# A change to a kernel

A Trainium2 kernel in Tile. Each change is traced through the code before it is run; then its result is given, and at the end why.

## The inputs

From the reference program:

~~~python
kernel_name = 'mk_conv_preact_d4_conv_nchw128_c5f77c'
~~~

The reference program's inputs, by name, type and shape:

~~~text
x: float32 [8, 128, 56, 56]
L0_conv_W_qkv: float32 [128, 384]
L0_conv_b_qkv: float32 [384]
L0_conv_lepe_w: float32 [128, 1, 3, 3]
L0_conv_lepe_b: float32 [128]
L0_conv_W_o: float32 [128, 128]
L0_conv_b_o: float32 [128]
L1_conv_gamma: float32 [128]
L1_conv_beta: float32 [128]
L1_conv_w_in: float32 [256, 128]
L1_conv_b_in: float32 [256]
L1_conv_w_ih: float32 [512, 256]
L1_conv_b_ih: float32 [512]
L1_conv_w_hh: float32 [512, 512]
L1_conv_b_hh: float32 [512]
L1_conv_w_out: float32 [128, 512]
L1_conv_b_out: float32 [128]
L2_conv_w3: float32 [128, 128, 3, 3]
L2_conv_w1: float32 [128, 128]
L2_conv_b: float32 [128, 128]
L3_conv_w1: float32 [128, 128, 3, 3]
L3_conv_w2: float32 [128, 128, 3, 3]
L3_conv_gamma1: float32 [128]
L3_conv_beta1: float32 [128]
L3_conv_mean1: float32 [128]
L3_conv_var1: float32 [128]
L3_conv_gamma2: float32 [128]
L3_conv_beta2: float32 [128]
L3_conv_mean2: float32 [128]
L3_conv_var2: float32 [128]
~~~

## The kernel

This version passes the check below. Parts that the changes do not touch are left out, as marked.

~~~python
import itertools
from contextlib import ExitStack
import numpy as np
import concourse.bass as bass
import concourse.tile as tile
from concourse import mybir
from concourse._compat import with_exitstack
F32 = mybir.dt.float32
I32 = mybir.dt.int32
U32 = mybir.dt.uint32
AF = mybir.ActivationFunctionType
ALU = mybir.AluOpType
AX = mybir.AxisListType
PSUM = bass.MemoryType.PSUM
P = 128
B = 8
HW = 56
NPX = HW * HW
NW = 7
WS = 8
NWIN = NW * NW
WPX = WS * WS
BLK = NW * WPX
NBLK = NPX // BLK
TOPK = 4
QSCALE = 128.0 ** -0.5
RIN, RH = 256, 512
# ... lines 28 to 30 left out
NCH = 21
TC = 150
LEAD = NCH * TC - NPX
WARM = 64
CL = P // 4
SEAM = 4e-6
@with_exitstack
def conv_stack_kernel(ctx: ExitStack, tc: tile.TileContext, a: dict, out: bass.AP):
    nc = tc.nc
    const = ctx.enter_context(tc.tile_pool(name="const", bufs=1))
    xpool = ctx.enter_context(tc.tile_pool(name="x", bufs=1))
    small = ctx.enter_context(tc.tile_pool(name="small", bufs=2))
    dram = ctx.enter_context(tc.tile_pool(name="dram", bufs=1, space=bass.MemoryType.DRAM))
    X = xpool.tile([P, B, NPX], F32, name="X")
    xkeep = dram.tile([B, P, NPX], F32, name="xkeep")
    def load_const(name, shape, pool=None):
        t = (pool or const).tile(shape, F32, name=f"c_{name}", tag=f"c_{name}")
        nc.scalar.dma_start(t, a[name])
        return t
    for b in range(2):
        nc.sync.dma_start(X[:, b, :], a["x"][b])
    gavg = load_const("gavg", [P, P])
    for b in range(2, B):
        nc.sync.dma_start(X[:, b, :], a["x"][b])
# ... lines 55 to 57 left out
    def inv_std(var, n, name):
        sd = small.tile([P, n], F32, name=f"sd_{name}", tag=f"sd{n}")
        nc.scalar.activation(sd, var, AF.Sqrt, bias=eps)
        r = small.tile([P, n], F32, name=f"r_{name}", tag=f"r{n}")
        nc.vector.reciprocal(r, sd)
        return sd, r
    def channel_stats(b, mv, name):
        st = small.tile([P, NBLK, 6], F32, name=f"st_{name}", tag="st")
        for i in range(NBLK):
            nc.vector.bn_stats(st[:, i, :], X[:, b, i * BLK : (i + 1) * BLK])
        nc.vector.bn_aggr(mv, st.rearrange("p i s -> p (i s)"))
    def group_stats(mean, var, n, psum, tag, name):
        pm = psum.tile([P, n], F32, name=f"pm_{name}", tag=tag)
        nc.tensor.matmul(pm, gavg, mean, start=True, stop=True)
        gm = small.tile([P, n], F32, name=f"gm_{name}", tag=f"gm{n}")
        nc.vector.tensor_copy(gm, pm)
        d = small.tile([P, n], F32, name=f"d_{name}", tag=f"d{n}")
        nc.vector.tensor_sub(d, mean, gm)
        e = small.tile([P, n], F32, name=f"e_{name}", tag=f"e{n}")
        nc.vector.tensor_mul(e, d, d)
        nc.vector.tensor_add(e, e, var)
        pv = psum.tile([P, n], F32, name=f"pv_{name}", tag=tag)
        nc.tensor.matmul(pv, gavg, e, start=True, stop=True)
        return gm, d, pv
    def group_norm(b, psum, tag, name, mv=None):
        if mv is None:
            mv = small.tile([P, 2], F32, name=f"mv_{name}", tag="mv")
            channel_stats(b, mv, name)
        gm, _, pv = group_stats(mv[:, 0:1], mv[:, 1:2], 1, psum, tag, name)
        _, r = inv_std(pv, 1, name)
        return gm, r
    with ExitStack() as l0:
        c0 = l0.enter_context(tc.tile_pool(name="c0", bufs=1))
# ... lines 91 to 102 stand in the diff
        wo = c0.tile([P, P], F32, name="wo")
        nc.scalar.dma_start(wo, a["L0_conv_W_o"])
        bqkv = c0.tile([P, 3], F32, name="bqkv")
        nc.scalar.dma_start(bqkv, a["L0_conv_b_qkv"].rearrange("(c p) -> p c", p=P))
        bv_row = c0.tile([P, P], F32, name="bv_row")
        nc.scalar.dma_start(
            bv_row, a["L0_conv_b_qkv"][2 * P : 3 * P].rearrange("(o c) -> o c", o=1).broadcast_to((P, P))
        )
        wlep = c0.tile([3 * CL, 3, 4, CL], F32, name="wlep")
        nc.scalar.dma_start(wlep, a["lepe_d"])
        lb = c0.tile([P, 1], F32, name="lb")
        nc.scalar.dma_start(lb, a["L0_conv_lepe_b"].rearrange("(p o) -> p o", o=1))
        bo = c0.tile([P, 1], F32, name="bo")
        nc.scalar.dma_start(bo, a["L0_conv_b_o"].rearrange("(p o) -> p o", o=1))
        bqs = c0.tile([P, 1], F32, name="bqs")
        nc.vector.tensor_scalar(bqs, bqkv[:, 0:1], QSCALE, None, ALU.mult)
        vimg = [dram.tile([P, PW, PW], F32, name=f"vimg{i}", tag=f"vimg{i}") for i in range(2)]
        vpix = [dram.tile([NWIN + 1, WPX, P], F32, name=f"vpix{i}", tag=f"vpix{i}") for i in range(2)]
        zero = c0.tile([P, 2, PW], F32, name="zero")
        nc.gpsimd.memset(zero, 0.0)
        vrow = []
        for i in range(2):
            nc.sync.dma_start(vimg[i][:, 0:PW:PW - 1, :], zero)
            t = c0.tile([P, WS, PW], F32, name=f"vrow{i}", tag=f"vrow{i}")
            nc.gpsimd.memset(t[:, :, 0:PW:PW - 1], 0.0)
            vrow.append(t)
        w3 = const.tile([3 * CL, 3, 4, CL], F32, name="w3")
        nc.scalar.dma_start(w3, a["w3_c"])
        m1 = c0.tile([P, P], F32, name="m1")
# ... lines 132 to 134 left out
        bmat = c0.tile([P, P], F32, name="bmat")
        nc.scalar.dma_start(bmat, a["L2_conv_b"])
        bsum = const.tile([P, 1], F32, name="bsum")
        nc.vector.tensor_reduce(bsum, bmat, AX.X, ALU.add)
# ... lines 139 to 144 left out
        for n in ("1", "2"):
            ga, be, me, va = (vec3(x + n) for x in ("gamma", "beta", "mean", "var"))
            _, s = inv_std(va, 1, f"l3_{n}")
            sc = const.tile([P, 1], F32, name=f"bns{n}", tag=f"bns{n}")
            nc.vector.tensor_mul(sc, s, ga)
            sh = const.tile([P, 1], F32, name=f"bnh{n}", tag=f"bnh{n}")
            nc.vector.tensor_mul(sh, me, sc)
            nc.vector.tensor_sub(sh, be, sh)
# ... lines 153 to 173 stand in the diff
                    nc.vector.bn_aggr(mv, stt.rearrange("p i s -> p (i s)"))
            def mean_mm():
# ... lines 176 to 182 stand in the diff
                st["e"] = small.tile([P, 1], F32, name=f"e0_{b}", tag="e0")
                nc.vector.tensor_mul(st["e"], d, d)
                nc.vector.tensor_add(st["e"], st["e"], mv[:, 1:2])
            def var_mm():
# ... lines 187 to 194 stand in the diff
            def normal(i):
                if i == 0:
                    invert()
                wins = slice(i * NW, (i + 1) * NW)
                nc.vector.tensor_scalar(
                    xw[:, wins, :].rearrange("p j (u v) -> p j u v", v=WS),
                    X[:, b, i * BLK : (i + 1) * BLK].rearrange("p (u j v) -> p j u v", u=WS, v=WS),
                    st["gm"], st["r"], ALU.subtract, ALU.mult,
                )
                nc.vector.tensor_reduce(xm[:, wins], xw[:, wins, :], AX.X, ALU.add)
            def keys_mm(i):
                st["pk", i] = psum(b, [P, BLK], f"pk_{b}_{i}")
                nc.tensor.matmul(
                    st["pk", i], wqkv[:, P : 2 * P], xwf[:, i * BLK : (i + 1) * BLK], start=True, stop=True
                )
            def keys_end(i):
                nc.vector.tensor_scalar(
                    kT[:, i * NW : (i + 1) * NW, :].rearrange("p w x -> p (w x)"), st["pk", i],
                    bqkv[:, 1:2], None, ALU.add,
                )
            def image_mm(i):
                st["pv", i] = psum(b, [P, BLK], f"pvt_{b}_{i}")
                nc.tensor.matmul(
                    st["pv", i], wqkv[:, 2 * P :], xwf[:, i * BLK : (i + 1) * BLK], start=True, stop=True
                )
            def image_end(i):
                t = vrow[i % 2]
                nc.scalar.activation(
                    t[:, :, 1 : 1 + HW].rearrange("p u (j v) -> p j u v", v=WS),
                    st["pv", i].rearrange("p (j u v) -> p j u v", u=WS, v=WS),
                    AF.Identity, bias=bqkv[:, 2:3],
                )
                nc.sync.dma_start(vimg[b % 2][:, 1 + i * WS : 1 + (i + 1) * WS, :], t)
            def pixels_mm(n):
                st["vp", n] = psum(b, [P, 4, P], f"pvp_{b}_{n}")
                for w in range(min(8, NWIN - 8 * n)):
                    h = (w % 2) * WPX
                    nc.tensor.matmul(
                        st["vp", n][h : h + WPX, w // 2, :], xw[:, 8 * n + w, :], wqkv[:, 2 * P :],
                        start=True, stop=True,
                    )
            def pixels_end(n):
                w0, pv = 8 * n, st["vp", n]
                t = strip.tile([P, 4, P], F32, name=f"vp_{b}_{n}", tag="vp")
                if n < NW - 1:
                    nc.vector.tensor_tensor(
                        t, pv, bv_row.rearrange("p (o c) -> p o c", o=1).broadcast_to((P, 4, P)), ALU.add
                    )
                    nc.sync.dma_start(
                        vpix[b % 2][w0 : w0 + 8].rearrange("(n h) x c -> (h x) n c", h=2), t
                    )
                else:
                    nc.vector.tensor_tensor(t[:WPX, 0, :], pv[:WPX, 0, :], bv_row[:WPX, :], ALU.add)
                    nc.sync.dma_start(vpix[b % 2][w0], t[:WPX, 0, :])
            def means_mm():
                st["pw"] = psum(b, [P, 2, NWIN], f"pw_{b}")
                for s in range(2):
                    nc.tensor.matmul(st["pw"][:, s], wqkv[:, s * P : (s + 1) * P], xm, start=True, stop=True)
            def means_end():
                st["qk"] = []
                for s, (mul, bias) in enumerate(((QSCALE / WPX, bqs), (1.0 / WPX, bqkv[:, 1:2]))):
                    t = samp.tile([P, NWIN], F32, name=f"qkw_{b}_{s}", tag=f"qkw{s}", bufs=1)
                    nc.vector.tensor_scalar(t, st["pw"][:, s], mul, bias, ALU.mult, ALU.add)
                    st["qk"].append(t)
            def route_mm():
                st["pl"] = psum(b, [NWIN, NWIN], f"pl_{b}")
                nc.tensor.matmul(st["pl"], st["qk"][0], st["qk"][1], start=True, stop=True)
            def route_end():
                logit = samp.tile([NWIN, NWIN], F32, name=f"logit_{b}", tag="logit", bufs=1)
                nc.vector.tensor_copy(logit, st["pl"])
                top = samp.tile([NWIN, 8], F32, name=f"top_{b}", tag="top", bufs=1)
                nc.vector.max(top, logit)
                topi = samp.tile([NWIN, 8], U32, name=f"topi_{b}", tag="topi", bufs=1)
                nc.vector.max_index(topi, top, logit)
                sel = samp.tile([NWIN, TOPK], I32, name=f"sel_{b}", tag="sel", bufs=1)
# ... lines 270 to 297 stand in the diff
                qs[b, i] = q
            return fill(mm, end)
        def neighbours(b, i):
            t = strip.tile([3 * CL, 4, (WS + 2) * PW], F32, name=f"v3_{b}_{i}", tag="v3", bufs=1)
            flat = vimg[b % 2].rearrange("(g c) u v -> c g (u v)", c=CL)
            for k in range(3):
                n = (WS + 2) * PW - k
                nc.sync.dma_start(
                    t[k * CL : (k + 1) * CL, :, :n], flat[:, :, i * WS * PW + k : i * WS * PW + k + n]
                )
            v3s[b, i] = t
        def depthwise(b, i):
            st = {}
            def mm():
                rows = v3s.pop((b, i)).rearrange("p g (u v) -> p g u v", v=PW)
                st["pl"] = ps_p.tile([P, WS, HW], F32, name=f"plep_{b}_{i}", tag="pp")
                for dy in range(3):
                    for g in range(4):
                        nc.tensor.matmul(
                            st["pl"][g * CL : (g + 1) * CL], wlep[:, dy, g, :], rows[:, g, dy : dy + WS, :HW],
                            start=(dy == 0), stop=(dy == 2),
                        )
# ... lines 320 to 326 stand in the diff
            nc.gpsimd.tensor_add(t, t, o[:, 1])
        def project(b, i):
            st, cols = {}, slice(i * BLK, (i + 1) * BLK)
            def mm():
                st["py"] = ps_p.tile([P, BLK], F32, name=f"py_{b}_{i}", tag="pp")
                nc.tensor.matmul(
                    st["py"], wo, lepes.pop((b, i)).rearrange("p u v -> p (u v)"), start=True, stop=True
                )
            def end():
                nc.vector.scalar_tensor_tensor(X[:, b, cols], st["py"], bo, X[:, b, cols], ALU.add, ALU.add)
                if i == 0:
                    st1[b] = small.tile([P, NBLK, 6], F32, name=f"st1_{b}", tag="st1")
                nc.vector.bn_stats(st1[b][:, i, :], X[:, b, cols])
                if i == NW - 1:
# ... lines 341 to 347 stand in the diff
            _, idx = nc.values_load_multi_w_load_instructions(
                selrs[b][0:1, w * TOPK : (w + 1) * TOPK],
                engines=[mybir.EngineType.Pool, mybir.EngineType.SP],
# ... lines 351 to 357 stand in the diff
                h = (t % 2) * WPX
                nc.sync.dma_start(
# ... lines 360 to 509 stand in the diff
        ps_1 = pre.enter_context(tc.tile_pool(name="ps_1", bufs=1, space=PSUM))
        win_t = c1.tile([P, RIN], F32, name="win_t")
        nc.sync.dma_start(win_t, a["w_in_t"])
        wih = c1.tile([P, KI, RH], F32, name="wih")
        nc.sync.dma_start(wih, a["w_ih_t"].rearrange("(k p) h -> p k h", p=P))
        whh = c1.tile([P, KH, RH], F32, name="whh")
        nc.sync.dma_start(whh, a["w_hh_t"].rearrange("(k p) h -> p k h", p=P))
        wout = c1.tile([P, KH, P], F32, name="wout")
# ... lines 518 to 531 left out
        mean = c1.tile([P, B], F32, name="mean1")
        nc.vector.tensor_copy(mean, mv1[:, :, 0])
        var = c1.tile([P, B], F32, name="var1")
        nc.vector.tensor_copy(var, mv1[:, :, 1])
        gm, d, pv = group_stats(mean, var, B, ps_1, "pa", "l1")
        sd, r = inv_std(pv, B, "l1")
# ... lines 538 to 540 left out
        nc.vector.tensor_reduce(mu, t, AX.X, ALU.add)
        nc.vector.tensor_scalar(mu, mu, 1.0 / B, None, ALU.mult)
# ... lines 543 to 545 left out
        nc.vector.tensor_mul(vr, var, r)
# ... lines 547 to 549 left out
        nc.vector.tensor_reduce(vb, vr, AX.X, ALU.add)
        nc.vector.tensor_scalar(vb, vb, 1.0 / B, None, ALU.mult)
        _, rb = inv_std(vb, 1, "l1b")
        nc.vector.tensor_mul(rb, rb, gamma)
        scl = c1.tile([P, B], F32, name="scl")
        nc.vector.tensor_scalar(scl, r, rb, None, ALU.mult)
        ctr = c1.tile([P, B], F32, name="ctr")
        nc.vector.scalar_tensor_tensor(ctr, sd, mu, gm, ALU.mult, ALU.add)
        pre.close()
        fast = ExitStack()
        row = fast.enter_context(tc.tile_pool(name="row", bufs=2))
        ps_r = fast.enter_context(tc.tile_pool(name="ps_r", bufs=2, space=PSUM))
        ps_a = fast.enter_context(tc.tile_pool(name="ps_a", bufs=2, space=PSUM))
        def pieces(t):
            c = 0 if t >= LEAD else 1
            at = c * TC + t - LEAD
# ... lines 566 to 600 left out
        def step(s, x, prev, hs, between=None):
            ps = [ps_r.tile([P, 2, NCH, B], F32, name=f"ps_{s}_{f}", tag=f"ps{f}") for f in range(2)]
            fresh = known(s) is None
            def mm(f, ks, h):
# ... lines 605 to 636 left out
        def outputs(s, hs):
            po = ps_a.tile([P, 2, NCH, B], F32, name=f"po_{s}", tag="po")
            def part(ks):
                for k in ks:
                    nc.tensor.matmul(po, wout[:, k, :], hs[k // 2][:, :, k % 2], start=(k == 0), stop=(k == KH - 1))
            def end():
                part((2, 3))
                for t in range(2):
                    c, dst = pieces(pixel(s) + t)
                    nc.vector.scalar_tensor_tensor(dst, po[:, t, c:], bout, dst, ALU.add, ALU.add)
            return [lambda: part((0, 1)), end]
        with tc.manual_schedule(engines={mybir.EngineType.PE}):
            END = WARM + TC
            x, prev, todo = prepare(0), None, []
            for s in range(0, END, 2):
# ... lines 652 to 666 left out
                if s + 2 == WARM:
                    first = [row.tile([P, 2, 2, NCH, B], F32, name=f"first{f}", tag=f"hs{f}", bufs=3) for f in range(2)]
# ... lines 669 to 675 left out
        for f in range(2):
            part = seam[:, 2 * f : 2 * f + 2]
# ... lines 678 to 695 left out
    with ExitStack() as l2:
        c2 = l2.enter_context(tc.tile_pool(name="c2", bufs=1))
        ps_g = l2.enter_context(tc.tile_pool(name="ps_g", bufs=2, space=PSUM))
# ... lines 699 to 706 left out
        def normed(b, pad, name, mv=None):
            gm, r = group_norm(b, ps_g, "pg", name, mv)
# ... lines 709 to 719 left out
        def spread(b):
            pad = pads2[b % 2]
            normed(b, pad, f"l2_{b}")
            flat = pad.rearrange("p u v -> p (u v)")
            for lo, hi in zip(CH, CH[1:]):
                for r in range(4):
                    for k in range(3):
                        n = (hi - lo) * PW - (k if hi == PW else 0)
                        queue = nc.sync if (r + k) % 2 == 0 else nc.scalar
                        queue.dma_start(
                            g3[k * CL : (k + 1) * CL, r, lo * PW : lo * PW + n],
                            flat[r * CL : (r + 1) * CL, lo * PW + k : lo * PW + k + n],
                        )
# ... lines 733 to 806 left out
        def prepare(b):
            end = {}
            mv = small.tile([P, 2], F32, name=f"mv3_{b}", tag="mv")
            def norm():
                gm, r = normed(b, pad3, f"l3_{b}", mv)
# ... lines 812 to 815 left out
            half = HW // 2
            sums = lambda y: column_sums(va, slice(1 + y, 1 + y + half), pad3[:, 1 + y : 1 + y + half, :])
            stats = lambda: channel_stats(b, mv, f"l3_{b}")
            return end, [stats, norm, lambda: sums(0), lambda: sums(half)]
        def layer3(b, end):
            then, steps = prepare(b + 1) if b + 1 < B else (None, [])
# ... lines 822 to 841 left out
        end, steps = prepare(0)
        for step in steps:
            step()
        for b in range(B):
            end = layer3(b, end)
def sequential_rnn(tc, a, X, c1, win_t, wih, whh, wout, bine, bg, bout, ctr, scl):
    nc = tc.nc
    with ExitStack() as st:
        seq = st.enter_context(tc.tile_pool(name="seq", bufs=1))
        row = st.enter_context(tc.tile_pool(name="seqrow", bufs=2))
        ps_r = st.enter_context(tc.tile_pool(name="sps_r", bufs=1, space=PSUM))
        ps_h = st.enter_context(tc.tile_pool(name="sps_h", bufs=1, space=PSUM))
        ps_a = st.enter_context(tc.tile_pool(name="sps_a", bufs=2, space=PSUM))
        _sequential_rnn(tc, a, X, seq, row, ps_r, ps_h, ps_a, win_t, wih, whh, wout, bine, bg, bout, ctr, scl)
def _sequential_rnn(tc, a, X, c1, row, ps_r, ps_h, ps_a, win_t, wih, whh, wout, bine, bg, bout, ctr, scl):
# ... lines 857 to 904 left out
    def outputs(off, h):
        u = next(uid)
        state = {}
        def mm(k):
            if k == 0:
                state["po"] = ps_a.tile([P, HW, B], F32, name=f"po_{u}", tag="pa")
            nc.tensor.matmul(state["po"], wout[:, k, :], h[k // 2][:, :, k % 2, :B], start=(k == 0), stop=(k == KH - 1))
# ... lines 912 to 917 left out
    def recur(i, between):
# ... lines 919 to 921 left out
        for t in range(HW):
            src, at = (hs[i], t - 1) if t else (hs[1 - i], HW - 1)
            pa = [ps_r.tile([P, RH // 2], F32, name=f"pa_{u}_{t}_{f}", tag=f"pa{f}") for f in range(2)]
            for f in range(2):
                for k in range(KH):
                    nc.tensor.matmul(
                        pa[f][32 * k : 32 * k + 32, :], src[k // 2][:, at, k % 2, :],
                        whh[:, k, f * (RH // 2) : (f + 1) * (RH // 2)], start=True, stop=True,
                    )
            for f in range(2):
                part = row.tile([P, RH // 2], F32, name=f"part_{u}_{t}_{f}", tag=f"part{f}")
                nc.vector.tensor_copy(part, pa[f])
                ph = ps_h.tile([P, 2, B], F32, name=f"ph_{u}_{t}_{f}", tag=f"ph{f}")
                for m in range(2):
                    nc.tensor.matmul(ph[:, m, :], part[:, m * P : (m + 1) * P], hsum, start=True, stop=True)
                g = row.tile([P, 2, B], F32, name=f"g_{u}_{t}_{f}", tag=f"g{f}")
                nc.vector.tensor_add(g, ph, xg[i][:, t, 2 * f : 2 * f + 2, :])
                nc.scalar.activation(hs[i][f][:, t, :, :B], g, AF.Tanh)
            while todo and (len(between) - len(todo)) * every <= t:
                todo.pop(0)()
        for step in todo:
            step()
    def row_pair(off, last):
        recur(0, gate_inputs(off + HW, xg[1]))
        recur(1, outputs(off, hs[0]) + ([] if last else gate_inputs(off + 2 * HW, xg[0])))
        for step in outputs(off + HW, hs[1]):
# ... lines 948 to 950 left out
    npair = HW // 2
    with tc.For_i(0, npair - 1, 1) as i:
        row_pair(i * (2 * HW), False)
    row_pair((npair - 1) * 2 * HW, True)
ORDER = np.arange(P).reshape(CL, 4).T.reshape(P)
def _layouts(inputs):
    g = {k: np.asarray(v) for k, v in inputs.items()}
    ch = np.arange(P)
    one = np.float32
    same = ORDER[:, None] % 4 == ORDER[None, :] % 4
    conv = lambda w: w[ORDER][:, ORDER].transpose(1, 2, 3, 0).reshape(P, 9, P)
    w3 = conv(g["L2_conv_w3"]).reshape(4, CL, 3, 3, 4, CL)
    lepe = np.zeros((3, CL, 3, 4, CL), one)
    lepe[:, np.arange(CL), :, :, np.arange(CL)] = (
        g["L0_conv_lepe_w"].reshape(4, CL, 3, 3).transpose(1, 3, 2, 0)
    )
    a = {
        "x": g["x"][:, ORDER].reshape(B, P, NPX),
        "lepe_d": lepe.reshape(3 * CL, 3, 4, CL),
        "w_in_t": g["L1_conv_w_in"].T[ORDER],
        "w_ih_t": g["L1_conv_w_ih"].T,
        "w_hh_t": g["L1_conv_w_hh"].T,
        "w_out_t": g["L1_conv_w_out"].T[:, ORDER],
        "w3_c": np.stack([w3[r, :, :, :, r, :] for r in range(4)]).transpose(3, 1, 2, 0, 4).reshape(3 * CL, 3, 4, CL),
        "w1_t": g["L2_conv_w1"].T[ORDER][:, ORDER],
        "w1c_t": conv(g["L3_conv_w1"]),
# ... lines 977 to 983 stand in the diff
    }
    for name in ("b_qkv", "lepe_b"):
        a["L0_conv_" + name] = g["L0_conv_" + name]
    a["L0_conv_W_qkv"] = g["L0_conv_W_qkv"][ORDER]
    a["L0_conv_W_o"] = g["L0_conv_W_o"][:, ORDER]
    a["L0_conv_b_o"] = g["L0_conv_b_o"][ORDER]
    for name in ("b_in", "b_ih", "b_hh"):
        a["L1_conv_" + name] = g["L1_conv_" + name]
# ... lines 992 to 994 left out
    for n in ("1", "2"):
        for name in ("gamma", "beta", "mean", "var"):
            a["L3_conv_" + name + n] = g["L3_conv_" + name + n][ORDER]
    return {k: np.ascontiguousarray(v) for k, v in a.items()}
def kernel(**inputs):
# ... lines 1000 to 1003 left out
    for name, v in _layouts(inputs).items():
        arrays[f"in_{name}_dram"] = v
        aps[name] = nc.dram_tensor(f"in_{name}_dram", v.shape, mybir.dt.from_np(v.dtype), kind="ExternalInput").ap()
# ... lines 1007 to 1010 left out
    y = r.results[0]["out_0_dram"].reshape(B, P, HW, HW)
    return y[:, np.argsort(ORDER)]
~~~

## The check

Each version is built for the chip and then run in the instruction-level simulator with its race detector on. The run must end, and the outputs must be finite and agree with the reference within bounds. A version can fail by a data race, a semaphore race, a deadlock, NaN or inf, wrong values, a read of memory that it has not written, or a refusal by the build. The simulator fills memory that was never written with NaN and refuses most reads of bytes that still belong to an earlier tile. Tile gives a tile its slot at its first write; tiles of one tag take their slots in the order in which the code first writes them, while other ready work may be reordered; a deadlock over slots is found when the kernel is built.

## Change 1, to the kernel above

~~~diff
--- before.py
+++ after.py
@@ -91,12 +91,12 @@
         samp = l0.enter_context(tc.tile_pool(name="samp", bufs=2))
         strip = l0.enter_context(tc.tile_pool(name="strip", bufs=2))
         win = l0.enter_context(tc.tile_pool(name="win", bufs=2))
-        ps_s = l0.enter_context(tc.tile_pool(name="ps_s", bufs=2, space=PSUM))
+        ps_s = l0.enter_context(tc.tile_pool(name="ps_s", bufs=1, space=PSUM))
         ps_t = l0.enter_context(tc.tile_pool(name="ps_t", bufs=1, space=PSUM))
         ps_o = l0.enter_context(tc.tile_pool(name="ps_o", bufs=1, space=PSUM))
         ps_p = l0.enter_context(tc.tile_pool(name="ps_p", bufs=1, space=PSUM))
         ident = load_const("ident", [P, P], c0)
-        hmask = load_const("hmask", [P, 4], c0)
+        hmask = load_const("hmask", [P, 2], c0)
         own = load_const("own", [P, P], c0)
         wqkv = c0.tile([P, 3 * P], F32, name="wqkv")
         nc.scalar.dma_start(wqkv, a["L0_conv_W_qkv"])
@@ -153,21 +153,18 @@
             bn.append((sc, sh))
         xw = samp.tile([P, NWIN, WPX], F32, name="xw", bufs=1)
         xwf = xw.rearrange("p w x -> p (w x)")
-        qs, ks, selrs, v3s, lepes, os_, st1 = {}, {}, {}, {}, {}, {}, {}
-        def fill(pe, end=None, before=None):
-            nothing = lambda: None
-            return before or nothing, pe, end or nothing
+        qs, ks, selrs, v3s, lepes, os_, st1, norms = {}, {}, {}, {}, {}, {}, {}, {}
+        def fill(pe, end=None, scalar=False):
+            return pe, end or (lambda: None), scalar
+        bank = itertools.count()
         def psum(b, shape, name):
             if b == 0:
-                return ps_s.tile(shape, F32, name=name, tag="s")
+                return ps_s.tile(shape, F32, name=name, tag=f"s{next(bank) % 4}")
             return ps_p.tile(shape, F32, name=name, tag="pp")
-        def preparation(b):
-            st = {}
-            xm = samp.tile([P, NWIN], F32, name=f"xm_{b}", tag="xm", bufs=1)
-            kT = samp.tile([P, NWIN, WPX], F32, name=f"kT_{b}", tag="kT")
-            mv = small.tile([P, 2], F32, name=f"mv0_{b}", tag="mv0")
-            stt = small.tile([P, NBLK, 6], F32, name=f"st0_{b}", tag="st0")
-            ks[b] = kT
+        def measure(b):
+            st = norms[b] = {}
+            mv = small.tile([P, 2], F32, name=f"mv0_{b}", tag="mv0", bufs=3)
+            stt = small.tile([P, NBLK, 6], F32, name=f"st0_{b}", tag="st0", bufs=3)
             def stats(i):
                 nc.vector.bn_stats(stt[:, i, :], X[:, b, i * BLK : (i + 1) * BLK])
                 if i == NBLK - 1:
@@ -176,7 +173,7 @@
                 st["pm"] = psum(b, [P, 1], f"pm0_{b}")
                 nc.tensor.matmul(st["pm"], gavg, mv[:, 0:1], start=True, stop=True)
             def mean_end():
-                st["gm"] = small.tile([P, 1], F32, name=f"gm0_{b}", tag="gm0")
+                st["gm"] = small.tile([P, 1], F32, name=f"gm0_{b}", tag="gm0", bufs=4)
                 nc.vector.tensor_copy(st["gm"], st["pm"])
                 d = small.tile([P, 1], F32, name=f"d0_{b}", tag="d0")
                 nc.vector.tensor_sub(d, mv[:, 0:1], st["gm"])
@@ -187,8 +184,14 @@
                 st["pv"] = psum(b, [P, 1], f"pv0_{b}")
                 nc.tensor.matmul(st["pv"], gavg, st["e"], start=True, stop=True)
             def var_end():
-                st["sd"] = small.tile([P, 1], F32, name=f"sd0_{b}", tag="sd0")
+                st["sd"] = small.tile([P, 1], F32, name=f"sd0_{b}", tag="sd0", bufs=4)
                 nc.scalar.activation(st["sd"], st["pv"], AF.Sqrt, bias=eps)
+            return stats, fill(mean_mm, mean_end), fill(var_mm, var_end, True)
+        def preparation(b):
+            st = norms.pop(b)
+            xm = samp.tile([P, NWIN], F32, name=f"xm_{b}", tag="xm", bufs=1)
+            kT = samp.tile([P, NWIN, WPX], F32, name=f"kT_{b}", tag="kT")
+            ks[b] = kT
             def invert():
                 st["r"] = small.tile([P, 1], F32, name=f"r0_{b}", tag="r0")
                 nc.vector.reciprocal(st["r"], st["sd"])
@@ -270,28 +273,21 @@
                 nc.vector.tensor_scalar(sel, topi[:, :TOPK], float(NWIN - 1), None, ALU.min)
                 selrs[b] = samp.tile([1, NWIN * TOPK], I32, name=f"selr_{b}", tag="selr")
                 nc.sync.dma_start(selrs[b], sel)
-            none = lambda: None
-            one, two = {}, {}
-            for i in range(NBLK):
-                one[i] = fill(none, before=lambda i=i: stats(i))
-            one[8] = fill(mean_mm, mean_end)
-            two[10] = fill(var_mm, var_end)
-            for i, at in enumerate((12, 16, 21, 26, 30, 35, 40)):
-                one[at] = fill(lambda i=i: keys_mm(i), lambda i=i: keys_end(i), lambda i=i: normal(i))
-            for n, at in enumerate((19, 22, 28, 33, 36, 41, 42)):
-                one[at] = fill(lambda n=n: pixels_mm(n), lambda n=n: pixels_end(n))
-            one[43] = fill(means_mm, means_end)
-            one[44] = fill(route_mm, route_end)
-            for i, at in enumerate((13, 20, 27, 29, 34, 38, 41)):
-                two[at] = fill(lambda i=i: image_mm(i), lambda i=i: image_end(i))
-            return one, two
+            return (
+                normal,
+                [fill(lambda i=i: keys_mm(i), lambda i=i: keys_end(i)) for i in range(NBLK)],
+                [fill(lambda i=i: image_mm(i), lambda i=i: image_end(i), True) for i in range(NBLK)],
+                [fill(lambda n=n: pixels_mm(n), lambda n=n: pixels_end(n)) for n in range(NBLK)],
+                fill(means_mm, means_end),
+                fill(route_mm, route_end),
+            )
         def queries(b, i):
             st = {}
             def mm():
                 st["pq"] = psum(b + i, [P, BLK], f"pq_{b}_{i}")
                 nc.tensor.matmul(st["pq"], wqkv[:, :P], xwf[:, i * BLK : (i + 1) * BLK], start=True, stop=True)
             def end():
-                q = strip.tile([P, NW, WPX], F32, name=f"q_{b}_{i}", tag="q")
+                q = strip.tile([P, NW, WPX], F32, name=f"q_{b}_{i}", tag="q", bufs=3)
                 nc.vector.tensor_scalar(
                     q.rearrange("p j x -> p (j x)"), st["pq"], bqkv[:, 0:1], QSCALE, ALU.add, ALU.mult
                 )
@@ -320,7 +316,11 @@
             def end():
                 lepes[b, i] = strip.tile([P, WS, HW], F32, name=f"lep_{b}_{i}", tag="lep")
                 nc.scalar.activation(lepes[b, i], st["pl"], AF.Identity, bias=lb)
-            return fill(mm, end)
+                if i + 1 < NBLK:
+                    neighbours(b, i + 1)
+                elif b + 1 < B:
+                    neighbours(b + 1, 0)
+            return fill(mm, end, True)
         def join(b, i):
             o, t = os_.pop((b, i)), lepes[b, i]
             nc.gpsimd.tensor_add(t, t, o[:, 0])
@@ -341,7 +341,7 @@
                     nc.vector.bn_aggr(mv1[:, b, :], st1[b].rearrange("p i s -> p (i s)"))
                     nc.sync.dma_start(xkeep[b], X[:, b, :])
             return fill(mm, end)
-        wins = {}
+        wins, pairs = {}, {}
         def gather(W):
             b, w = divmod(W, NWIN)
             i, j = divmod(w, NW)
@@ -351,7 +351,7 @@
                 min_val=0, max_val=NWIN - 1,
                 skip_runtime_bounds_check_because="indices of maxima over 49 values, clamped to 48",
             )
-            kw = win.tile([P, TOPK, WPX], F32, name=f"ks_{W}", tag="ks", bufs=3)
+            kw = win.tile([P, TOPK, WPX], F32, name=f"ks_{W}", tag="ks")
             vw = win.tile([P, 2, P], F32, name=f"vs_{W}", tag="vs", bufs=4)
             for t in range(TOPK):
                 nc.gpsimd.tensor_copy(kw[:, t : t + 1, :], ks[b][:, bass.ds(idx[t], 1), :])
@@ -360,150 +360,222 @@
                     vw[h : h + WPX, t // 2, :],
                     vpix[b % 2][bass.ds(idx[t], 1)].rearrange("o x c -> (o x) c"),
                 )
-            qm = win.tile([P, 4, WPX], F32, name=f"qm_{W}", tag="qm")
+            qm = win.tile([P, 2, WPX], F32, name=f"qm_{W}", tag="qm")
             nc.gpsimd.tensor_tensor(
-                qm, qs[b, i][:, j : j + 1, :].broadcast_to((P, 4, WPX)),
-                hmask.rearrange("p (h o) -> p h o", o=1).broadcast_to((P, 4, WPX)), ALU.mult,
+                qm, qs[b, i][:, j : j + 1, :].broadcast_to((P, 2, WPX)),
+                hmask.rearrange("p (h o) -> p h o", o=1).broadcast_to((P, 2, WPX)), ALU.mult,
             )
             wins[W] = dict(kw=kw.rearrange("p t x -> p (t x)"), vw=vw, qm=qm)
-        def scores(W):
-            s_ = wins[W]
-            s = ps_s.tile([P, 4, TOPK * WPX], F32, name=f"s_{W}", tag="s")
-            for g in (0, 2, 1, 3):
-                h = slice((g // 2) * 64, (g // 2 + 1) * 64)
-                nc.tensor.matmul(
-                    s[:, g, :], s_["qm"][h, 2 * (g % 2) : 2 * (g % 2) + 2, :], s_["kw"][h], start=True, stop=True
-                )
-            s_["s"] = s
-        def maxima(W):
-            s_ = wins[W]
-            s_["nmax"] = win.tile([P, 4], F32, name=f"nmax_{W}", tag="nmax")
-            nc.vector.tensor_reduce(s_["nmax"], s_["s"], AX.X, ALU.max, negate=True)
-        def exponentials(W):
-            s_ = wins[W]
-            e = win.tile([P, 4, TOPK * WPX], F32, name=f"e_{W}", tag="e")
-            den = win.tile([P, 4], F32, name=f"den_{W}", tag="den")
-            for g in range(4):
+        def scores(p):
+            s_ = pairs[p] = dict(
+                s=[ps_s.tile([P, 2, TOPK * WPX], F32, name=f"s_{p}_{g}", tag=f"s{g}") for g in range(4)],
+                nmax=win.tile([P, 4, 2], F32, name=f"nmax_{p}", tag="nmax"),
+                den=win.tile([P, 2, 4], F32, name=f"den_{p}", tag="den"),
+            )
+            for o in range(2):
+                w = wins[2 * p + o]
+                for g in range(4):
+                    h = slice(g * CL, (g + 1) * CL)
+                    nc.tensor.matmul(
+                        s_["s"][g][:, o, :], w["qm"][h].rearrange("p h x -> p (h x)"), w["kw"][h],
+                        start=True, stop=True,
+                    )
+                w["e"] = win.tile([P, 4, TOPK * WPX], F32, name=f"e_{2 * p + o}", tag=f"e{o}", bufs=1)
+        def maxima(p, g):
+            s_ = pairs[p]
+            nc.vector.tensor_reduce(s_["nmax"][:, g, :], s_["s"][g], AX.X, ALU.max, negate=True)
+        def exponentials(p, g):
+            s_ = pairs[p]
+            for o in range(2):
                 nc.scalar.activation(
-                    e[:, g, :], s_["s"][:, g, :], AF.Exp, bias=s_["nmax"][:, g : g + 1],
-                    accum_out=den[:, g : g + 1],
-                )
-            s_.update(e=e, den=den)
-        def divisors(W):
-            s_ = wins[W]
-            rden = win.tile([P, 4], F32, name=f"rden_{W}", tag="rden")
-            nc.vector.reciprocal(rden, s_["den"])
-            s_["r"] = win.tile([P, 4, CL], F32, name=f"rc_{W}", tag="rc")
-            nc.gpsimd.tensor_tensor(
-                s_["r"], rden.rearrange("p (g o) -> p g o", o=1).broadcast_to((P, 4, CL)),
-                own.rearrange("p (g c) -> p g c", c=CL), ALU.mult,
-            )
+                    wins[2 * p + o]["e"][:, g, :], s_["s"][g][:, o, :], AF.Exp, bias=s_["nmax"][:, g, o : o + 1],
+                    accum_out=s_["den"][:, o, g : g + 1],
+                )
+        def divisors(p):
+            rden = win.tile([P, 2, 4], F32, name=f"rden_{p}", tag="rden")
+            nc.vector.reciprocal(rden, pairs[p]["den"])
+            pairs[p]["r"] = win.tile([P, 2, 4, CL], F32, name=f"rc_{p}", tag="rc", bufs=1)
+            for o in range(2):
+                nc.gpsimd.tensor_tensor(
+                    pairs[p]["r"][:, o],
+                    rden[:, o].rearrange("p (g c) -> p g c", c=1).broadcast_to((P, 4, CL)),
+                    own.rearrange("p (g c) -> p g c", c=CL), ALU.mult,
+                )
         def turn(W):
             s_ = wins[W]
-            s_["pt"] = [ps_t.tile([P, 4, P], F32, name=f"pt_{W}_{c}", tag=f"pt{c}") for c in range(2)]
+            pt = [ps_t.tile([P, 4, P], F32, name=f"pt_{W}_{c}", tag=f"pt{c}") for c in range(2)]
             for c in range(2):
                 for g in range(4):
-                    nc.tensor.transpose(s_["pt"][c][:, g, :], s_["e"][:, g, c * P : (c + 1) * P], ident)
+                    nc.tensor.transpose(pt[c][:, g, :], s_["e"][:, g, c * P : (c + 1) * P], ident)
             s_["eT"] = [win.tile([P, 4, P], F32, name=f"eT_{W}_{c}", tag=f"eT{c}") for c in range(2)]
-        def values(W):
-            s_ = wins[W]
-            po = ps_o.tile([P, 2, 2, WPX], F32, name=f"po_{W}", tag="po")
-            nc.tensor.transpose(
-                po[:, 1].rearrange("p h x -> p (h x)"), s_["r"].rearrange("p g c -> p (g c)"), ident
-            )
-            for c in range(2):
-                for g in range(4):
-                    ch = slice(g * CL, (g + 1) * CL)
-                    nc.tensor.matmul(
-                        po[ch, 0].rearrange("p h x -> p (h x)"), s_["vw"][:, c, ch], s_["eT"][c][:, g, :],
-                        start=(c == 0), stop=(c == 1),
-                    )
-            s_["po"] = po
-            s_["d"] = win.tile([P, 2, WPX], F32, name=f"d_{W}", tag="d")
-            nc.scalar.copy(s_["d"], po[:, 1])
-        def divide(W):
-            b, w = divmod(W, NWIN)
-            i, j = divmod(w, NW)
-            s_ = wins.pop(W)
-            if j == 0:
-                os_[b, i] = strip.tile([P, 2, WS, HW], F32, name=f"o_{b}_{i}", tag="o")
-            nc.vector.tensor_tensor(
-                os_[b, i][:, :, :, j * WS : (j + 1) * WS],
-                s_["po"][:, 0].rearrange("p h (u v) -> p h u v", v=WS),
-                s_["d"].rearrange("p h (u v) -> p h u v", v=WS), ALU.mult,
-            )
+            nc.vector.tensor_copy(s_["eT"][0], pt[0])
+            nc.scalar.copy(s_["eT"][1], pt[1])
+        def values(p):
+            po = ps_o.tile([P, 2, 2, 2 * WPX], F32, name=f"po_{p}", tag="po")
+            for o in range(2):
+                nc.tensor.transpose(po[:, o, 1], pairs[p]["r"][:, o].rearrange("p g c -> p (g c)"), ident)
+            for o in range(2):
+                s_ = wins[2 * p + o]
+                for c in range(2):
+                    for g in range(4):
+                        ch = slice(g * CL, (g + 1) * CL)
+                        nc.tensor.matmul(
+                            po[ch, o, 0], s_["vw"][:, c, ch], s_["eT"][c][:, g, :],
+                            start=(c == 0), stop=(c == 1),
+                        )
+            pairs[p]["po"] = po
+        def spread(p):
+            pairs[p]["d"] = win.tile([P, 2, 2 * WPX], F32, name=f"d_{p}", tag="d", bufs=1)
+            nc.scalar.copy(pairs[p]["d"], pairs[p]["po"][:, :, 1])
+        def divide(p):
+            s_ = pairs.pop(p)
+            for o in range(2):
+                W = 2 * p + o
+                b, w = divmod(W, NWIN)
+                i, j = divmod(w, NW)
+                del wins[W]
+                if j == 0:
+                    os_[b, i] = strip.tile([P, 2, WS, HW], F32, name=f"o_{b}_{i}", tag="o")
+                n = 2 if o == 0 and j + 1 < NW else 1
+                if o == 1 and j > 0:
+                    continue
+                dst = os_[b, i].rearrange("p h u v -> p (h u) v")[:, :, j * WS : (j + n) * WS]
+                nc.vector.tensor_tensor(
+                    dst.rearrange("p r (o v) -> p o r v", v=WS),
+                    s_["po"][:, o : o + n, 0].rearrange("p o (r v) -> p o r v", v=WS),
+                    s_["d"][:, o : o + n].rearrange("p o (r v) -> p o r v", v=WS), ALU.mult,
+                )
         def run(f):
-            for part in f:
+            for part in f[:2]:
                 part()
-        one, two = preparation(0)
-        for at in sorted({*one, *two}):
-            for f in (one, two):
-                if at in f:
-                    run(f[at])
-        run(queries(0, 0))
+        stats, mean, var = measure(0)
+        for i in range(NBLK):
+            stats(i)
+        run(mean)
+        run(var)
+        normal, keys, image, pixels, means, route = preparation(0)
+        for i in range(NBLK):
+            normal(i)
+            run(keys[i])
+            run(image[i])
+            if i:
+                run(pixels[i - 1])
+        for f in (pixels[-1], means, route, queries(0, 0), queries(0, 1)):
+            run(f)
         neighbours(0, 0)
-        END = B * NWIN
+        END, FIRST = B * NWIN // 2, -2
+        LIGHT, ONE, LONG = range(3)
+        made, jobs, hooks = {}, [], {}
+        def once(make, b):
+            if (make, b) not in made:
+                made[make, b] = make(b)
+            return made[make, b]
+        def job(ready, due, get, scalar=False, size=ONE):
+            jobs.append((due, ready, len(jobs), get, scalar, size))
+        def hook(p, f):
+            hooks.setdefault(p, []).append(f)
+        def pair_of(b, w):
+            return (b * NWIN + w) // 2
+        for b in range(B):
+            for i in range(NBLK):
+                q, last = pair_of(b, i * NW), pair_of(b, i * NW + NW - 1)
+                if b or i > 1:
+                    job(q - 8, q - 5, lambda b=b, i=i: queries(b, i))
+                job(q, last - 1, lambda b=b, i=i: depthwise(b, i), True, LONG)
+                job(last + 2, last + 5, lambda b=b, i=i: project(b, i))
+        for b in range(1, B):
+            at = [FIRST + i // 4 for i in range(NBLK)] if b == 1 else [pair_of(b - 2, 0) + 2 + 2 * i for i in range(NBLK)]
+            for i in range(NBLK):
+                hook(at[i], lambda b=b, i=i: once(measure, b)[0](i))
+            job(at[-1] + 1, at[-1] + 3, lambda b=b: once(measure, b)[1], size=LIGHT)
+            job(at[-1] + 2, at[-1] + 5, lambda b=b: once(measure, b)[2], True, LIGHT)
+            at = [pair_of(b - 1, i * NW) - 4 for i in range(NBLK)]
+            if b == 1:
+                at = [max(t, 3 + 5 * i // 2) for i, t in enumerate(at)]
+            due = pair_of(b, 0) - 3
+            for i in range(NBLK):
+                hook(at[i], lambda b=b, i=i: once(preparation, b)[0](i))
+                job(at[i] + 1, due, lambda b=b, i=i: once(preparation, b)[1][i])
+                job(at[i] + 1, due if i < 2 else pair_of(b, i * NW) - 8,
+                    lambda b=b, i=i: once(preparation, b)[2][i], True)
+                job(at[min(i + 1, NBLK - 1)] + 1, due, lambda b=b, i=i: once(preparation, b)[3][i])
+            job(at[-1] + 1, due - 2, lambda b=b: once(preparation, b)[4], size=LIGHT)
+            job(due - 1, due - 1, lambda b=b: once(preparation, b)[5], size=LIGHT)
+        jobs.sort(key=lambda t: t[:3])
+        plan = {}
+        for p in range(FIRST, END + 6):
+            ready = [t for t in jobs if t[1] <= p]
+            light = next((t for t in ready if t[5] == LIGHT), None)
+            ready = [t for t in ready if t[5] > LIGHT]
+            if ready and ready[0][5] == LONG and ready[0][0] <= p:
+                light = None
+            one = two = None
+            for t in ready:
+                scalar, size = t[4:]
+                if light and scalar or one and LONG == size and len(ready) < 12:
+                    continue
+                if not one and not scalar:
+                    one = t
+                elif not two:
+                    two = t
+                if one and two or two and two[5] == LONG and len(ready) < 12:
+                    break
+            plan[p] = (one, two, light)
+            for t in filter(None, plan[p]):
+                assert p <= t[0] + (t[5] == LONG), ("late", p, t)
+                jobs.remove(t)
+        assert not jobs
         ET = mybir.EngineType
         with tc.manual_schedule(engines={ET.PE, ET.Activation, ET.DVE, ET.Pool}):
-            gather(0)
-            late = None
-            one, two = {}, {}
-            for W in range(-1, END + 4):
-                b, w = divmod(W, NWIN)
-                i, j = divmod(w, NW)
-                here = 0 <= W < END
-                if w == 0 and here:
-                    one, two = preparation(b + 1) if b + 1 < B else ({}, {})
-                first, second = one.get(w) if here else None, two.get(w) if here else None
-                if here and j == 2:
-                    second = depthwise(b, i)
-                if here and j == 4:
-                    if i + 1 < NW:
-                        first = queries(b, i + 1)
-                    elif b + 1 < B:
-                        first = queries(b + 1, 0)
-                if W >= NW and j == 3:
-                    first = project(*divmod(W // NW - 1, NW))
-                if W + 2 < END:
-                    gather(W + 2)
-                if W + 1 < END:
-                    scores(W + 1)
-                if 0 <= W - 2 < END:
-                    divide(W - 2)
-                if here:
-                    divisors(W)
-                if W >= NW and j == 1:
-                    join(*divmod(W // NW - 1, NW))
-                if W + 1 < END:
-                    maxima(W + 1)
-                if late:
-                    late()
-                late = None
-                if here:
-                    turn(W)
-                    nc.vector.tensor_copy(wins[W]["eT"][0], wins[W]["pt"][0])
-                    nc.scalar.copy(wins[W]["eT"][1], wins[W]["pt"][1])
-                if W + 1 < END:
-                    exponentials(W + 1)
-                if first:
-                    first[1]()
-                    first[2]()
-                if 0 <= W - 1 < END:
-                    values(W - 1)
-                if second:
-                    second[0]()
-                    second[1]()
-                    late = second[2]
-                then = one.get(w + 1) if here else None
+            for p in range(FIRST, END + 6):
+                now, then = 0 <= p < END, 0 <= p + 1 < END
+                one, two, light = (t and t[3]() for t in plan[p])
+                E, O = 2 * p + 2, 2 * p + 1
                 if then:
-                    then[0]()
-                if here and w == 0 and 0 in one:
-                    one[0][0]()
-                if here and j == 3:
-                    if i + 1 < NW:
-                        neighbours(b, i + 1)
-                if here and w == NWIN - 2 and b + 1 < B:
-                    neighbours(b + 1, 0)
+                    scores(p + 1)
+                    maxima(p + 1, 0)
+                    maxima(p + 1, 1)
+                    exponentials(p + 1, 0)
+                if now:
+                    turn(O)
+                if then:
+                    maxima(p + 1, 2)
+                    maxima(p + 1, 3)
+                    exponentials(p + 1, 1)
+                if one:
+                    one[0]()
+                    one[1]()
+                if now:
+                    values(p)
+                if p + 2 < END:
+                    gather(E + 2)
+                    gather(E + 3)
+                if then:
+                    exponentials(p + 1, 2)
+                    exponentials(p + 1, 3)
+                if now:
+                    spread(p)
+                for f in hooks.get(p, ()):
+                    f()
+                if two:
+                    two[0]()
+                    if not two[2]:
+                        two[1]()
+                if then:
+                    divisors(p + 1)
+                    turn(E)
+                if now:
+                    divide(p)
+                if two and two[2]:
+                    two[1]()
+                if light:
+                    light[0]()
+                    light[1]()
+                if now:
+                    for W in (O - 1, O):
+                        b, w = divmod(W, NWIN)
+                        if w % NW == NW - 1:
+                            join(b, w // NW)
     with ExitStack() as l1:
         c1 = l1.enter_context(tc.tile_pool(name="c1", bufs=1))
         pre = ExitStack()
@@ -977,7 +1049,7 @@
         "w2c_t": conv(g["L3_conv_w2"]),
         "ident": np.eye(P, dtype=one),
         "gavg": (ORDER[:, None] // 4 == ORDER[None, :] // 4).astype(one) / one(4),
-        "hmask": (ch[:, None] // 16 % 4 == np.arange(4)[None, :]).astype(one),
+        "hmask": (ch[:, None] // 16 % 2 == np.arange(2)[None, :]).astype(one),
         "own": (ch[:, None] // 64 == ch[None, :] // 16 % 2).astype(one),
         "hsum": (ch[:, None] % 32 == np.arange(B)[None, :]).astype(one),
         "m1": (~same).astype(one),
~~~

### Trace

1. Hunks in order.
 - `ps_s` bufs 2 to 1; `hmask` becomes [P, 2].
 - `fill` becomes (pe, end, scalar). `psum(0, ..)` rotates tags s0..s3. `measure` is split out with mv0/st0 bufs 3.
 - gm0 and sd0 get bufs 4; `invert` moves into the new `preparation`.
 - `preparation` returns job lists; q gets bufs 3.
 - `depthwise` end now issues `neighbours`.
 - `gather`: ks bufs 2, qm two heads wide.
 - Scores to divide work on window pairs: s0..s3, e0/e1 bufs 1, rc and d bufs 1, po two windows wide.
 - A job planner replaces the fixed slots; the main loop runs p = -2..201.
 - The `hmask` input is computed modulo 2.

2. PSUM space. `[P, 2, TOPK * WPX]` is 2·256·4 = 2048 B, one bank; four tags make 4 banks. pt0 and pt1 take 2, `po` [2,2,128] takes 1, pp takes 1: eight, all there are. Prologue tiles of 448 or 512 floats fit a bank. SBUF: ks loses 1 KiB, qm 1 KiB, q gains 1792 B, and e stays at 8 KiB; growth is negligible.

3. Do scores still separate heads? Group g is 32 channels, two heads of 16; `ch // 16 % 2` selects one of them. lhsT is 32×128, rhs 32×256, output 128×256. Partition h·64+x agrees with `own`, where `ch // 64` meets `ch // 16 % 2`. The four row groups write at once, but into `s_["s"][g]`, each its own bank. The Trainium skill's PSUM page forbids different row tiles in one bank; here one bank only ever sees one row tile within a pair.

4. Does `values` lose partial sums? Transposes fill `po[:, o, 1]` first. For o=0, c=0 starts and c=1 adds in each quadrant; only then does o=1 start and clear the bank's bits. The PSUM page says bits are cleared, not data, so the finished o=0 sums and the transposes remain. No two groups are open in one quadrant.

5. `divide` by hand. Pair 0: o=0, j=0, n=2 writes both windows; o=1, j=1 is skipped. Pair 3: o=0, j=6, n=1; o=1, j=0 allocates the next strip and writes n=1. Pair 24: window 48 is batch 0 j=6, window 49 is batch 1 j=0. Each window is written once. The views are [P, n, 16, 8], one PSUM and one SBUF input: legal on VectorE.

6. e1 has one slot, and `exponentials(p + 1, 0)` writes window 2p+3 before `turn(O)` reads window 2p+1 in the code. Is that a cycle? ACT waits at its o=1 instruction for the PE transposes of 2p+1. PE reaches them after `scores(p + 1)`, whose banks were freed by exponentials in iteration p-1. The pt slots were emptied by the copies of `turn(E)` in iteration p-1, earlier on ACT and DVE. The transposes therefore need nothing behind the blocked ACT instruction.

7. Gather slots. At p, `gather(E + 2)` follows `scores(p + 1)`, which frees ks and qm, and `values(p)`, which frees the vs slots of 2p and 2p+1. First trips: p=-2 gathers 0 and 1; p=-1 scores pair 0 and turns window 0; p=0 turns 1 and runs values(0). At p=193 the last gather is 390 and 391. eT has two slots for windows 2p and 2p+1, both read before `turn(E)`.

8. xw is single. Does `normal(b+1, i)` overwrite data that `queries(b, i)` needs? Normals run at pair_of(b, 7i)-4; queries are due at -5. Strictly earlier. Keys 0, image 0 and pixels 0 of a batch are due only at -3, after the next batch's normal 0 at -4, but they are ready some 20 pairs earlier and sort first among equals, so the backlog does not reach that point. `means` is due at -5.

9. vimg order. `neighbours(b, i)` needs image i+1; it runs in depthwise(b, i-1), ready at q(i-1). Image i+1 is due at pair_of(b, 7(i+1))-8 = q(i-1)-1. For neighbours(b+1, 0) with even b, images 0 and 1 are due at depthwise(b, 6)'s ready time, but one scalar job runs per iteration and earlier due sorts first. The overwrite by image(b+2, 0) starts at pair_of(b+1,0)-3, while neighbours(b, 6) is out by -4.

10. kT has two slots. For odd b, the last window of b-1 is gathered at pair_of(b,0)-2, while keys(b+1, 0) is ready at -3. Could DVE block on the slot while Pool waits for DVE's reciprocal? That would be a cycle. Planner near that point, relative to pair_of(b,0): -7 depthwise(b-1,5) alone; -6 means as light with keys 6 and pixels 5; -5 pixels 6 and project 4; -4 route with queries(b,1); -3 depthwise(b-1,6) is first, LONG, and breaks alone; -2 project(b-1,5) and image 6. Keys(b+1,0), due much later, comes at -1. The gap is narrow but holds if no older backlog differs; more backlog would delay the keys further.

11. lep has two slots: project(i) is ready at last+2, due last+5; depthwise(i+2) is ready at last+4, due last+6, so project sorts ahead. q's three slots: the write of q3 is ready at p=2, the last gather from q0 is at p=1. pp has one slot, and each `end` precedes the next `mm` in code.

12. Start of batch 1: stats at -2 and -1, mean at 0, var at 1; the first normal is at 3. `st["sd"]` exists by then. Depthwise(0,0), pushed off twice by light work, goes at 2, its due time. The route job must run exactly at pair_of-4; depthwise(b-1,5), done by -5, does not suppress it. A full enumeration of the `assert` deadlines is not made here.

13. Weighing: no certain fault is found. The riskiest access is the kT slot with its one-iteration margin, closed by the LONG `break` at -3 and by due-order at -2. The remaining risk is the planner's asserts or a slot cycle at build. The forecast is that the version passes.

Verdict before the run: it passes the check (chance of passing: 77 in 100).

### Result

The version passed the check. It also gave the right result on a Trainium2 chip.

## Why change 1 passed

A near version failed with a data race:

~~~text
PsumBankConflict: PSUM bank conflict (core 0): PE WRITE(s_0_0_435) and the earlier PE WRITE(s_0_0_435) both use PSUM bank 0, partitions 0-31, and nothing orders them: the earlier instruction is PE instruction #71 and engine PE is only synchronized with PE instructions through #70. PSUM collision: two Tensor Engine matmuls from different row tiles (stationary operands at SBUF partitions 0 and 32, tiling mode 32x128) write the same PSUM bank quadrant (partitions 0-127 and 0-127) without ordering. The PE array runs different row tiles of one tiling mode concurrently; on trn2 this is NRT error 1004 (PSUM_COLLISION) at 4 or more fp32 columns per matmul and silently wrong sums at 1-2 columns.
[cut]
~~~

From that version to this one (the hunks that bear on the fault; 2 others are left out):

~~~diff
--- before.py
+++ after.py
@@ -368,30 +368,27 @@
             wins[W] = dict(kw=kw.rearrange("p t x -> p (t x)"), vw=vw, qm=qm)
         def scores(p):
-            E, O = wins[2 * p], wins[2 * p + 1]
-            banks = [ps_s.tile([P, 2, TOPK * WPX], F32, name=f"s_{p}_{k}", tag=f"s{k}") for k in range(4)]
-            E["s"], O["s"] = banks[:2], banks[2:]
-            for half in range(2):
-                for s_, odd in ((E, half), (O, 1 - half)):
-                    for k in range(2):
-                        g = 2 * k + odd
-                        h = slice(g * CL, (g + 1) * CL)
-                        nc.tensor.matmul(
-                            s_["s"][k][:, odd, :], s_["qm"][h].rearrange("p h x -> p (h x)"), s_["kw"][h],
-                            start=True, stop=True,
-                        )
-            pairs[p] = dict(den=win.tile([P, 2, 4], F32, name=f"den_{p}", tag="den"))
-            for o, s_ in enumerate((E, O)):
-                s_["nmax"] = win.tile([P, 4], F32, name=f"nmax_{2 * p + o}", tag=f"nmax{o}")
-                s_["e"] = win.tile([P, 4, TOPK * WPX], F32, name=f"e_{2 * p + o}", tag=f"e{o}", bufs=1)
-                s_["den"] = pairs[p]["den"][:, o]
-        def maxima(W, k):
-            s_ = wins[W]
-            nc.vector.tensor_reduce(s_["nmax"][:, 2 * k : 2 * k + 2], s_["s"][k], AX.X, ALU.max, negate=True)
-        def exponentials(W):
-            s_ = wins[W]
-            for g in range(4):
+            s_ = pairs[p] = dict(
+                s=[ps_s.tile([P, 2, TOPK * WPX], F32, name=f"s_{p}_{g}", tag=f"s{g}") for g in range(4)],
+                nmax=win.tile([P, 4, 2], F32, name=f"nmax_{p}", tag="nmax"),
+                den=win.tile([P, 2, 4], F32, name=f"den_{p}", tag="den"),
+            )
+            for o in range(2):
+                w = wins[2 * p + o]
+                for g in range(4):
+                    h = slice(g * CL, (g + 1) * CL)
+                    nc.tensor.matmul(
+                        s_["s"][g][:, o, :], w["qm"][h].rearrange("p h x -> p (h x)"), w["kw"][h],
+                        start=True, stop=True,
+                    )
+                w["e"] = win.tile([P, 4, TOPK * WPX], F32, name=f"e_{2 * p + o}", tag=f"e{o}", bufs=1)
+        def maxima(p, g):
+            s_ = pairs[p]
+            nc.vector.tensor_reduce(s_["nmax"][:, g, :], s_["s"][g], AX.X, ALU.max, negate=True)
+        def exponentials(p, g):
+            s_ = pairs[p]
+            for o in range(2):
                 nc.scalar.activation(
-                    s_["e"][:, g, :], s_["s"][g // 2][:, g % 2, :], AF.Exp, bias=s_["nmax"][:, g : g + 1],
-                    accum_out=s_["den"][:, g : g + 1],
+                    wins[2 * p + o]["e"][:, g, :], s_["s"][g][:, o, :], AF.Exp, bias=s_["nmax"][:, g, o : o + 1],
+                    accum_out=s_["den"][:, o, g : g + 1],
                 )
         def divisors(p):
~~~

The delicate place is `scores`. Its stationary operand `w["qm"][h]` takes 32 partitions, so groups 0 to 3 start at SBUF partitions 0, 32, 64 and 96: four row tiles that the PE array runs concurrently. The deciding rule is in both the message and the PSUM page: different row tiles of one tiling mode may not write one bank quadrant without ordering. `s_["s"][g][:, o, :]` keeps it by choosing the bank by group. Bank s0 gets only row tile 0 from both windows, and its `[P, 2, TOPK * WPX]` is exactly 2048 B.

The near version chose the bank by window and by pair of groups, in `s_["s"][k][:, odd, :]` with `g = 2 * k + odd`. So `s_0_0` received g=0 (partition 0), then g=1 (partition 32). Its order put three matmuls between them, which orders nothing. The message names that tile and partitions 0 and 32.

The kernel before the change had 64-row tiles, and `s[:, g, :]` placed g=0,1 in one bank and g=2,3 in the next, so the bank again followed the row half.

Two starts per bank are harmless: each output is complete after one matmul, and a start clears bits, not data.

The trace in hindsight. The forecast was right. Step 3 decided it: each bank "only ever sees one row tile".

Step 10's planner list is false, and not only for b=1. For b=1 it says "-6 means as light"; `max(t, 3 + 5 * i // 2)` puts the last normal at p=18, so means is ready at 19, which is -5. It says "-3 depthwise(b-1,6) is first"; at p=21 `project(0, 4)`, due 22, sorts before that depthwise, due 23, and image 2 takes the other place. Depthwise runs at 23, so step 13's LONG `break` at -3 does not close this case. Keys 5 and pixels 5 run at -5, and keys 6 and pixels 6 at -4, ahead of the project and queries that the list puts there. For b=3 means is at -6 as listed, but at -3 `project(2, 4)`, due 71, again sorts before `depthwise(2, 6)`, due 72. Jobs with earlier due times still hold keys(2,0), due 46, beyond p=22; it comes at p=30, not at -1.

Step 8's backlog claim was partly a guess. Its normals at pair_of(b, 7i)-4 hold only from batch 2 on; the same `max` makes those of batch 1 later, which is harmless. The result settles the asserts and slot cycles left open in steps 12 and 13.

To carry over. When a change splits a matmul's contraction into smaller row tiles, list for each PSUM bank the stationary start partitions that write it. Issue distance between two row tiles does not order them.
